# A change to a kernel

A Trainium2 kernel in raw Bass. Each change is traced through the code before it is run; then its result is given, and at the end why.

## The inputs

The reference program's inputs, by name, type and shape:

~~~text
L0_attn_x: float32 [8, 256, 256]
L0_attn_Wq: float32 [256, 2048]
L0_attn_bq: float32 [2048]
L0_attn_Wk: float32 [256, 2048]
L0_attn_bk: float32 [2048]
L0_attn_Wv: float32 [256, 2048]
L0_attn_bv: float32 [2048]
L0_attn_Wo: float32 [2048, 256]
L0_attn_bo: float32 [256]
L0_ffn_router: float32 [256, 8]
L0_ffn_w_up_gate: float32 [8, 256, 352]
L0_ffn_w_down: float32 [8, 176, 256]
L0_ffn_shared_w_up_gate: float32 [256, 1408]
L0_ffn_shared_w_down: float32 [704, 256]
~~~

## The kernel

This version passes the check below. Parts that the changes do not touch are left out, as marked.

~~~python
from contextlib import ExitStack
import concourse.bass as bass
from concourse import mybir
P = 128
F32 = mybir.dt.float32
F32R = mybir.dt.float32r
BF16 = mybir.dt.bfloat16
U32 = mybir.dt.uint32
ALU = mybir.AluOpType
ACT = mybir.ActivationFunctionType
AX_X = mybir.AxisListType.X
LN_EPS = 1e-5
MASKED = -3.0e38
CHUNK = 512
CT = CHUNK // P
CAP_FACTOR = 1.25
TOP_K = 2
D_HEAD = 128
class Split:
    def __init__(self, ctx, nc, name, shape):
        self.hi = ctx.enter_context(nc.sbuf_tensor(name + "_hi", shape, F32R))
        self.lo = ctx.enter_context(nc.sbuf_tensor(name + "_lo", shape, F32R))
# ... lines 23 to 29 left out
def sub_rounded(eng, out_lo, full, hi):
    return eng.tensor_tensor(out_lo, full, hi.bitcast(F32), ALU.subtract)
def open_at_one(eng, *sems):
    for s in sems:
        eng.nop().then_inc(s, 1)
def wait_past(eng, sem, count):
    if not (isinstance(count, int) and count <= 0):
        eng.wait_ge(sem, count)
def hold(eng, sem, value):
    eng.wait_ge(sem, value)
    eng.nop(nofuse=True)
class Consts:
    def __init__(self, ctx, nc, n_experts):
        sb = lambda name, shape, dt: ctx.enter_context(nc.sbuf_tensor(name, shape, dt))
        self.ident = sb("ident", [P, P], F32)
        self.ident_bf = sb("ident_bf", [P, P], BF16)
        self.before = sb("before", [P, P], BF16)
        self.ones = sb("ones", [P, P], BF16)
# ... lines 48 to 51 left out
        self.zeros = sb("zeros", [P, 2 * P], F32)
    def build(self, pool, sem):
        E = self.expert_id.shape[1]
# ... lines 55 to 63 left out
        pool.memset(self.zeros[:], 0.0).then_inc(sem, 1)
# ... lines 65 to 86 left out
class LayerNorm:
    def __init__(self, ctx, sems, nc, tag, D, n_xn):
        sb = lambda name, shape: ctx.enter_context(nc.sbuf_tensor(tag + name, shape, F32))
# ... lines 90 to 94 left out
        sem = lambda name: sems.new(tag + name)
# ... lines 96 to 102 left out
    def moments(self, dve, X, c):
        u = c % 2
        for a in range(CT):
            ins = dve.bn_stats(self.stats[u][:, a, :], X[:, c * CT + a, :])
        ins.then_inc(self.s_step, 1)
        dve.wait_ge(self.s_step, 3 * c + 1)
        for a in range(CT):
            ins = dve.bn_aggr(self.mean_var[u][:, a, :], self.stats[u][:, a, :])
        ins.then_inc(self.s_step, 1)
        dve.wait_ge(self.s_step, 3 * c + 2)
        dve.tensor_scalar(self.var_eps[u][:], self.mean_var[u][:, :, 1], LN_EPS, None,
                          ALU.add).then_inc(self.s_step, 1)
    def normalise(self, dve, X, c):
        u = c % 2
        if c >= len(self.xn):
            dve.wait_ge(self.s_tp, 2 * (c - len(self.xn) + 1))
        dve.wait_ge(self.s_rstd, c + 1)
        for a in range(CT):
            ins = dve.tensor_scalar(self.xn[c % len(self.xn)][:, a, :], X[:, c * CT + a, :],
                                    self.mean_var[u][:, a, 0:1], self.rstd[u][:, a:a + 1],
                                    ALU.subtract, ALU.mult)
        ins.then_inc(self.s_xn, 1)
# ... lines 125 to 136 left out
    def split_hi(self, nc, act, XT, ps, c, bank):
        for k in range(self.KD):
            act.wait_ge(self.s_tp, 2 * c + k + 1)
            b = (bank + k) * CHUNK
            nc.scalar.activation(XT.hi[:, k, c * CHUNK:(c + 1) * CHUNK], ps[:, b:b + CHUNK], ACT.Copy).then_inc(self.s_hi, 1)
    def split_lo(self, nc, dve, XT, ps, c, bank):
        for k in range(self.KD):
# ... lines 144 to 146 left out
            sub_rounded(nc.vector, XT.lo[:, k, cols], ps[:, b:b + CHUNK], XT.hi[:, k, cols]).then_inc(self.s_lo, 1)
def ffn_block(sems, nc, tag, ps, C, X, w, x_in, out, xbuf, ybuf, fill_xbuf):
    D, E = w["router"].shape
    I = w["w_down"].shape[1]
    J = w["shared_w_down"].shape[0]
    NT = X.shape[1]
    T = NT * P
    NCH = NT // CT
    KD = D // P
    CAP = -(-int(T * TOP_K * CAP_FACTOR) // E)
    ST = CAP // P
    assert CAP % P == 0 and KD == 2 and NCH % 2 == 0
    JF, JR = J // P, J % P
    NJ = JF + 1
    IR = I - P
    UPW = 2 * P + 64 + IR
# ... lines 163 to 170 stand in the diff
        ln = LayerNorm(ctx, sems, nc, tag, D, NCH)
        XT = Split(ctx, nc, tag + "xT", [P, KD, T])
        raw_up = sb("raw_up", [P, KD, 2 * J])
        raw_dn = sb("raw_down", [P, NJ, D])
        SU = Split(ctx, nc, tag + "sh_up", [P, KD, 2 * J])
        SD = Split(ctx, nc, tag + "sh_down", [P, NJ, D])
        raw_r = sb("raw_router", [P, KD, E])
        RT = sb("router", [P, KD, 64], F32R)
# ... lines 179 to 184 stand in the diff
        IX = sb("top8_ix", [P, CT, 8], U32)
        IXF = sb("expert_of", [P, TOP_K, CT])
# ... lines 187 to 193 stand in the diff
        OVER = sb("over", [P, TOP_K * CT])
# ... lines 195 to 205 stand in the diff
        WD = Split(ctx, nc, tag + "ex_down", [P, 2, D])
        XE = sb("ex_rows", [P, ST, D])
        XET = Split(ctx, nc, tag + "ex_xT", [P, KD, CAP])
        OE = sb("ex_out", [P, ST, D])
        s_const = sem("const")
        s_x = [sem(f"x{c}") for c in range(NCH)]
        s_wr = sem("w_router")
        s_wu_raw, s_wd_raw = sem("sh_up_raw"), sem("sh_down_raw")
        s_fill = sem("fill")
        s_rt = sem("router_split")
        s_su_hi, s_su_lo = sem("sh_up_hi"), sem("sh_up_lo")
        s_sd_hi, s_sd_lo = sem("sh_down_hi"), sem("sh_down_lo")
        s_ltp, s_lt, s_lgp = sem("logitsT_psum"), sem("logitsT"), sem("logits_psum")
        s_rank, s_chosen = sem("rank"), sem("chosen")
        s_carry = sem("carry")
        s_pos, s_slot = sem("pos_psum"), sem("slot")
        s_scat = [sem(f"scatter{c}") for c in range(NCH)]
        s_up = sem("up_psum")
        s_sg, s_prod, s_hhi, s_hlo = sem("silu"), sem("prod"), sem("h_hi"), sem("h_lo")
        s_dn, s_y = sem("down_psum"), sem("y")
        s_ex_pad = sem("ex_pad")
        s_ewu, s_ewd, s_xe = sem("ex_wu_raw"), sem("ex_wd_raw"), sem("ex_rows")
        s_ewu_hi, s_ewu_lo, s_ewd_hi, s_ewd_lo = sem("ex_wu_hi"), sem("ex_wu_lo"), sem("ex_wd_hi"), sem("ex_wd_lo")
        s_etp, s_ext_hi, s_ext_lo = sem("ex_xT_psum"), sem("ex_xT_hi"), sem("ex_xT_lo")
        s_eup = sem("ex_up_psum")
        s_esg, s_eprod, s_ehhi, s_ehlo = sem("ex_silu"), sem("ex_prod"), sem("ex_h_hi"), sem("ex_h_lo")
        s_edn, s_eo = sem("ex_down_psum"), sem("ex_out")
# ... lines 233 to 240 stand in the diff
        EH = [[m[:, i * CAP:(i + 1) * CAP] for i in range(2)] for m in (H.hi, H.lo)]
        hcols = lambda q: slice(q % HS * CHUNK, (q % HS + 1) * CHUNK)
        assert NJ % HS == 0 and NJ % 2 == 0 and 2 * CAP <= HS * CHUNK
        jrows = lambda q: P if q < JF else JR
# ... lines 245 to 251 stand in the diff
            tiles = [(q * 2 * P, P, 2 * (q % 2)), (q * 2 * P + P, P, 2 * (q % 2) + 1)] if q < JF else \
                    [(q * 2 * P, 2 * JR, 2 * (q % 2))]
            for col, m, b in tiles:
                for k in range(KD):
                    ins = matmul3(nc, bank(b, p=m), pair(SU, slice(None), k, slice(col, col + m)),
                                  pair(XT, slice(None), k, bass.ds(n * CHUNK, CHUNK)),
                                  k == 0, k == KD - 1)
                ins.then_inc(s_up, 1)
        def pe_down(pe, n, q):
            pe.wait_ge(s_hlo, NJ * n + q + 1)
            if q == 0:
                wait_past(pe, s_y, n)
            m = jrows(q)
            for a in range(CT):
                cols = slice(q % HS * CHUNK + a * P, q % HS * CHUNK + (a + 1) * P)
                ins = matmul3(nc, ps[:, 4 * CHUNK + a * D:4 * CHUNK + (a + 1) * D], pair(H, slice(0, m), cols),
                              pair(SD, slice(0, m), q), q == 0 and a % 2 == 0, q == NJ - 1 and a % 2 == 1,
                              skip_group_check=True)
            ins.then_inc(s_dn, 1)
        def act_silu(act, n, q):
            act.wait_ge(s_up, UPS * n + 2 * q + 1)
            wait_past(act, s_prod, NJ * n + q - 1)
            m = jrows(q)
            nc.scalar.activation(SG[0:m, q % 2, :], bank(2 * (q % 2), p=m), ACT.Silu).then_inc(s_sg, 1)
        def act_hhi(act, n, q):
            wait_past(act, s_dn, NJ * n + q - HS + 1)
            act.wait_ge(s_prod, NJ * n + q + 1)
            m = jrows(q)
            nc.scalar.activation(H.hi[0:m, hcols(q)], HF[0:m, q % 2, :], ACT.Copy).then_inc(s_hhi, 1)
        def dve_prod(dve, n, q):
            dve.wait_ge(s_sg, NJ * n + q + 1)
            dve.wait_ge(s_up, UPS * n + min(2 * q + 2, UPS))
            wait_past(dve, s_hlo, NJ * n + q - 1)
            b = 2 * (q % 2)
            up = ps[0:P, (b + 1) * CHUNK:(b + 2) * CHUNK] if q < JF else ps[JR:2 * JR, b * CHUNK:(b + 1) * CHUNK]
            m = jrows(q)
            nc.vector.tensor_tensor(HF[0:m, q % 2, :], SG[0:m, q % 2, :], up, ALU.mult).then_inc(s_prod, 1)
        def dve_hlo(dve, n, q):
            dve.wait_ge(s_hhi, NJ * n + q + 1)
            m = jrows(q)
            sub_rounded(nc.vector, H.lo[0:m, hcols(q)], HF[0:m, q % 2, :],
                        H.hi[0:m, hcols(q)]).then_inc(s_hlo, 1)
        def dve_y(dve, n):
            dve.wait_ge(s_dn, NJ * (n + 1))
# ... lines 296 to 304 stand in the diff
        @block.sync
        def _(sp):
            def load_x(c):
                if x_in is not None:
                    sp.dma_start(X[:, c * CT:(c + 1) * CT, :],
                                 x_in[c * CHUNK:(c + 1) * CHUNK, :].rearrange("(a p) d -> p a d", p=P)).then_inc(s_x[c], 16)
            load_x(0)
            sp.dma_start(raw_r[:], w["router"].rearrange("(k p) e -> p k e", p=P)).then_inc(s_wr, 16)
            load_x(1)
            for k in range(KD):
                for z in range(2):
                    src = w["shared_w_up_gate"][k * P:(k + 1) * P, z * J:(z + 1) * J]
                    sp.dma_start(raw_up[:, k, 0:2 * P * JF].rearrange("p (j z n) -> p j z n", z=2, n=P)[:, :, z, :],
                                 src[:, 0:P * JF].rearrange("p (j n) -> p j n", n=P)).then_inc(s_wu_raw, 16)
                    sp.dma_start(raw_up[:, k, 2 * P * JF + z * JR:2 * P * JF + (z + 1) * JR],
                                 src[:, P * JF:J]).then_inc(s_wu_raw, 16)
            load_x(2)
            load_x(3)
            sp.dma_start(raw_dn[:, 0:JF, :], w["shared_w_down"][0:JF * P, :].rearrange("(j p) d -> p j d", p=P)
                         ).then_inc(s_wd_raw, 16)
            sp.dma_start(raw_dn[0:JR, JF, :], w["shared_w_down"][JF * P:J, :]).then_inc(s_wd_raw, 16)
            if fill_xbuf:
                sp.wait_ge(s_const, 1)
                rows = E * CAP // P
                half = rows // 2
                for z in range(2):
                    sp.dma_start(xbuf[z * half * P:(z + 1) * half * P, :].rearrange("(p r) d -> p r d", p=P),
                                 C.zeros[:, None, :].broadcast_to([P, half, D])).then_inc(s_fill, 16)
            def load_up(e):
                src = w["w_up_gate"][bass.ds(e, 1), :, :].rearrange("a (k p) n -> p (a k) n", p=P)
                for dst, at, n in ((0, 0, P), (P, I, P), (2 * P, P, IR), (2 * P + 64, I + P, IR)):
                    sp.dma_start(raw_wu[:, :, dst:dst + n], src[:, :, at:at + n]).then_inc(s_ewu, 16)
            def load_down(e):
                src = w["w_down"][bass.ds(e, 1), :, :].rearrange("a i d -> (a i) d")
                sp.dma_start(raw_wd[:, 0, :], src[0:P, :]).then_inc(s_ewd, 16)
                sp.dma_start(raw_wd[0:IR, 1, :], src[P:I, :]).then_inc(s_ewd, 16)
            def load_rows(e):
                sp.dma_start(XE[:], xbuf[bass.ds(e * CAP, CAP), :].rearrange("(s p) d -> p s d", p=P)).then_inc(s_xe, 16)
# ... lines 343 to 345 left out
            for c in range(NCH):
                sp.wait_ge(s_scat[c], 16 * TOP_K * CT)
            load_rows(0)
            with sp.Fori(0, E - 1) as e:
# ... lines 350 to 352 left out
                sp.wait_ge(s_etp, 3 * e + 3)
                load_rows(e + 1)
                sp.wait_ge(s_ewd_hi, e + 1)
                sp.wait_ge(s_ewd_lo, e + 1)
                load_down(e + 1)
# ... lines 358 to 364 stand in the diff
                sp.wait_ge(s_out, 48)
        @block.gpsimd
        def _(pool):
            open_at_one(pool, s_oe_free)
            if fill_xbuf:
                C.build(pool, s_const)
# ... lines 371 to 373 left out
            ln.inverse_root(nc.gpsimd, C, 0)
            ln.inverse_root(nc.gpsimd, C, 1)
            ln.inverse_root(nc.gpsimd, C, 2)
            if fill_xbuf:
                pool.wait_ge(s_fill, 32)
            for c in range(NCH):
                pool.wait_ge(s_slot, 1 + 5 * c + 5)
                for k in range(TOP_K):
                    for a in range(CT):
                        z = k * CT + a
                        nc.gpsimd.indirect_dma_start(
                            out=xbuf, out_offset=bass.IndirectOffsetOnAxis(ap=SCI[c][:, z:z + 1], axis=0),
                            in_=ln.xn[c][:, a, :], in_offset=None,
                            bounds_check=E * CAP - 1, oob_is_err=False).then_inc(s_scat[c], 16)
                if c == 0:
                    ln.inverse_root(nc.gpsimd, C, 3)
# ... lines 390 to 410 stand in the diff
            def split_hi(dst, src):
                return nc.scalar.activation(dst, src, ACT.Copy)
            def up_hi(g):
                act.wait_ge(s_wu_raw, 16 * 4 * KD)
                split_hi(SU.hi[:, :, up_cols(g)], raw_up[:, :, up_cols(g)]).then_inc(s_su_hi, 1)
            def logits(c):
                act.wait_ge(s_ltp, c + 1)
                nc.scalar.activation(LT[:, c % 2, :], bank(LTB[c], p=64), ACT.Copy).then_inc(s_lt, 1)
            ln.split_hi(nc, act, XT, ps, 0, TPB[0])
            ln.split_hi(nc, act, XT, ps, 1, TPB[1])
            up_hi(0)
# ... lines 422 to 444 stand in the diff
                split_hi(WU.hi[:], raw_wu[:]).then_inc(s_ewu_hi, 1)
            def weights_down(e):
                act.wait_ge(s_ewd, 32 * (e + 1))
                act.wait_ge(s_edn, 1 + ST * e)
                split_hi(WD.hi[:], raw_wd[:]).then_inc(s_ewd_hi, 1)
            def rows(e):
                for g, (s0, ns) in enumerate(TG):
                    act.wait_ge(s_etp, 3 * e + g + 1)
                    src = bank(4 + g, ns * D).rearrange("p (s k t) -> p k s t", k=KD, t=P)
                    dst = XET.hi[:, :, s0 * P:(s0 + ns) * P].rearrange("p k (s t) -> p k s t", t=P)
                    split_hi(dst, src).then_inc(s_ext_hi, 1)
            def silu(e, z):
                m = P if z % 2 == 0 else IR
                act.wait_ge(s_eup, 1 + 6 * e + (1, 3, 4, 6)[z])
                act.wait_ge(s_eprod, 1 + 4 * e + max(z - 1, 0))
                nc.scalar.activation(SG[0:m, z % 2, 0:HALF], bank((0, 2, 3, 1)[z], HALF, m), ACT.Silu).then_inc(s_esg, 1)
            def h_hi(e, z):
# ... lines 462 to 464 left out
                act.wait_ge(s_eprod, 1 + 4 * e + z + 1)
                cols = slice((z // 2) * HALF, (z // 2 + 1) * HALF)
                split_hi(EH[0][z % 2][0:m, cols], HF[0:m, z % 2, 0:HALF]).then_inc(s_ehhi, 1)
# ... lines 468 to 473 left out
            def outs(e):
                act.wait_ge(s_oe_free, 1 + e)
                for s in range(ST):
                    act.wait_ge(s_edn, 1 + ST * e + s + 1)
                    nc.scalar.activation(OE[:, s, :], bank(7 - 4 * (s % 2), D), ACT.Copy).then_inc(s_eo, 1)
                act.wait_ge(s_eo, 1 + ST * (e + 1))
                act.dma_start(ybuf[bass.ds(e * CAP, CAP), :].rearrange("(s p) d -> p s d", p=P), OE[:]).then_inc(s_ybuf, 16)
# ... lines 481 to 483 left out
            with act.Fori(0, E - 1) as e:
                hidden(e)
                rows(e + 1)
                weights_up(e + 1)
                outs(e)
                weights_down(e + 1)
# ... lines 490 to 511 stand in the diff
                ln.moments(nc.vector, X, c)
            def up_lo(g):
                dve.wait_ge(s_su_hi, g + 1)
                sub_rounded(nc.vector, SU.lo[:, :, up_cols(g)], raw_up[:, :, up_cols(g)], SU.hi[:, :, up_cols(g)]
                            ).then_inc(s_su_lo, 1)
            def rank(c, u):
# ... lines 518 to 520 left out
                hold(dve, s_rank, 6 * c + 1)
# ... lines 522 to 524 left out
                hold(dve, s_rank, 6 * c + 2)
# ... lines 526 to 530 left out
                nc.vector.tensor_copy(IXF[:], IX[:, :, 0:TOP_K].rearrange("p a k -> p k a")).then_inc(s_rank, 1)
                dve.wait_ge(s_rank, 6 * c + 4)
                ixf = IXF[:].rearrange("p k a -> p (k a)")
                nc.vector.tensor_scalar(BASE[u][:], ixf, float(CAP), None, ALU.mult)
                nc.vector.tensor_tensor(OH[u][:], C.expert_id[:, None, :].broadcast_to([P, TOP_K * CT, E]),
                                        ixf[:, :, None].broadcast_to([P, TOP_K * CT, E]), ALU.is_equal).then_inc(s_rank, 1)
                dve.wait_ge(s_rank, 6 * c + 5)
                nc.vector.tensor_tensor(M[u][:], OH[u][:, 0:CT, :], OH[u][:, CT:2 * CT, :], ALU.add).then_inc(s_chosen, 1)
                dve.wait_ge(s_chosen, c + 1)
# ... lines 540 to 547 stand in the diff
                nc.vector.tensor_tensor(POS[:].rearrange("p (k a) e -> p k a e", a=CT),
                                        OH[u][:].rearrange("p (k a) e -> p k a e", a=CT),
                                        pos[:, None, :, :].broadcast_to([P, TOP_K, CT, E]), ALU.mult).then_inc(s_slot, 1)
                dve.wait_ge(s_slot, 1 + 5 * c + 1)
                nc.vector.tensor_reduce(PK[:], POS[:], AX_X, ALU.add).then_inc(s_slot, 1)
                dve.wait_ge(s_slot, 1 + 5 * c + 2)
                nc.vector.tensor_scalar(OVER[:], PK[:], float(CAP), float(NOSLOT), ALU.is_ge, ALU.mult)
                nc.vector.tensor_scalar(VALID[:, c, :], PK[:], float(CAP), None, ALU.is_lt)
                nc.vector.scalar_tensor_tensor(out=SLOT[:], in0=PK[:], scalar=float(CAP - 1), in1=BASE[u][:],
                                               op0=ALU.min, op1=ALU.add).then_inc(s_slot, 1)
                dve.wait_ge(s_slot, 1 + 5 * c + 3)
                nc.vector.tensor_copy(GIX[:, c, :], SLOT[:]).then_inc(s_slot, 1)
                nc.vector.tensor_tensor(SCI[c][:], SLOT[:], OVER[:], ALU.add).then_inc(s_slot, 1)
            moments(0)
# ... lines 562 to 602 stand in the diff
            dve_y(dve, 1)
            gap = GAP[:].rearrange("p c a -> p (c a)")
            inv = LG[:].rearrange("p a e -> p (a e)")[:, 0:NT]
            dve.wait_ge(s_exp, 1)
            nc.vector.tensor_scalar(inv, gap, 1.0, None, ALU.add).then_inc(s_cw, 1)
            dve.wait_ge(s_cw, 1)
            nc.vector.reciprocal(inv, inv).then_inc(s_cw, 1)
            dve.wait_ge(s_cw, 2)
            inv_c = inv.rearrange("p (c a) -> p c a", a=CT)
            nc.vector.scalar_tensor_tensor(out=CW[:, :, 0:CT], in0=inv_c, scalar=0.5, in1=VALID[:, :, 0:CT],
                                           op0=ALU.mult, op1=ALU.mult)
            nc.vector.tensor_tensor(gap, gap, inv, ALU.mult).then_inc(s_cw, 1)
            dve.wait_ge(s_cw, 3)
            nc.vector.scalar_tensor_tensor(out=CW[:, :, CT:2 * CT], in0=GAP[:], scalar=0.5, in1=VALID[:, :, CT:2 * CT],
                                           op0=ALU.mult, op1=ALU.mult).then_inc(s_cw, 1)
            def weights_up(e):
                dve.wait_ge(s_ewu_hi, e + 1)
                sub_rounded(nc.vector, WU.lo[:], raw_wu[:], WU.hi[:]).then_inc(s_ewu_lo, 1)
            def weights_down(e):
                dve.wait_ge(s_ewd_hi, e + 1)
                sub_rounded(nc.vector, WD.lo[:], raw_wd[:], WD.hi[:]).then_inc(s_ewd_lo, 1)
            def rows(e):
                for g, (s0, ns) in enumerate(TG):
                    dve.wait_ge(s_ext_hi, 3 * e + g + 1)
                    for k in range(KD):
                        src = bank(4 + g, ns * D).rearrange("p (s k t) -> p k s t", k=KD, t=P)[:, k]
                        cols = slice(s0 * P, (s0 + ns) * P)
                        hi = XET.hi[:, k, cols].rearrange("p (s t) -> p s t", t=P)
                        ins = sub_rounded(nc.vector, XET.lo[:, k, cols].rearrange("p (s t) -> p s t", t=P), src, hi)
                    ins.then_inc(s_ext_lo, 1)
            def prod(e, z):
# ... lines 634 to 637 left out
                dve.wait_ge(s_ehlo, 1 + 4 * e + max(z - 1, 0))
                b, p0 = ((1, 0), (2, 64), (0, 0), (1, 64))[z]
                nc.vector.tensor_tensor(HF[0:m, z % 2, 0:HALF], SG[0:m, z % 2, 0:HALF],
                                        ps[p0:p0 + m, b * CHUNK:b * CHUNK + HALF], ALU.mult).then_inc(s_eprod, 1)
            def h_lo(e, z):
                m = P if z % 2 == 0 else IR
                cols = slice((z // 2) * HALF, (z // 2 + 1) * HALF)
                dve.wait_ge(s_ehhi, 1 + 4 * e + z + 1)
                sub_rounded(nc.vector, EH[1][z % 2][0:m, cols], HF[0:m, z % 2, 0:HALF],
                            EH[0][z % 2][0:m, cols]).then_inc(s_ehlo, 1)
# ... lines 648 to 654 left out
            weights_down(0)
            rows(0)
            with dve.Fori(0, E - 1) as e:
                hidden(e)
                rows(e + 1)
# ... lines 660 to 687 stand in the diff
            def logitsT(c):
                pe.wait_ge(ln.s_lo, 2 * c + 2)
                for k in range(KD):
                    for z, m in enumerate((XT.hi, XT.lo)):
                        ins = nc.tensor.matmul(bank(LTB[c], p=64), RT[:, k, :], m[:, k, c * CHUNK:(c + 1) * CHUNK],
                                               start=(k == 0 and z == 0), stop=(k == KD - 1 and z == 1))
                ins.then_inc(s_ltp, 1)
            def logits(c):
                pe.wait_ge(s_lt, c + 1)
                for a in range(CT):
                    at = LGB[c] * CHUNK + a * E
                    ins = nc.tensor.matmul(ps[:, at:at + E], LT[:, c % 2, a * P:(a + 1) * P], C.fold[:], start=True, stop=True)
                ins.then_inc(s_lgp, 1)
            def positions(c):
                pe.wait_ge(s_chosen, c + 1)
                pe.wait_ge(s_rank, 6 * min(c, 1) + 1)
                if c:
                    pe.wait_ge(s_carry, c)
                u = c % 2
                for a in range(CT):
                    at = POB[c] * CHUNK + a * E
                    o = ps[:, at:at + E]
# ... lines 710 to 716 stand in the diff
                pe.wait_ge(s_const, 3)
            ln.transpose(nc, pe, C, ps, 0, TPB[0])
            ln.transpose(nc, pe, C, ps, 1, TPB[1])
            logitsT(0)
            logitsT(1)
            logits(0)
            logits(1)
            def slot(k, n, q):
# ... lines 725 to 756 stand in the diff
                pe_down(pe, 1, q)
            def transposes(e):
                pe.wait_ge(s_xe, 16 * (e + 1))
                pe.wait_ge(s_ext_lo, 1 + 3 * e)
                for g, (s0, ns) in enumerate(TG):
                    for s in range(ns):
                        for k in range(KD):
                            at = (4 + g) * CHUNK + s * D + k * P
                            ins = nc.tensor.transpose(ps[:, at:at + P], XE[:, s0 + s, k * P:(k + 1) * P], C.ident[:])
                    ins.then_inc(s_etp, 1)
            def up(e):
                pe.wait_ge(s_ewu_lo, e + 1)
                pe.wait_ge(s_ext_lo, 1 + 3 * e + 3)
                for z, (col, m, b) in enumerate([(0, P, 0), (P, P, 1), (2 * P, 64 + IR, 2),
                                                 (0, P, 3), (P, P, 0), (2 * P, 64 + IR, 1)]):
                    h = z // 3
                    pe.wait_ge(s_eprod, 1 + 4 * e + (1 if z >= 4 else 0))
                    if z == 3:
                        pe.wait_ge(s_eo, 1 + ST * e)
                    for k in range(KD):
                        ins = matmul3(nc, bank(b, HALF, m), pair(WU, slice(None), k, slice(col, col + m)),
                                      pair(XET, slice(None), k, slice(h * HALF, (h + 1) * HALF)), k == 0, k == KD - 1)
# ... lines 779 to 786 stand in the diff
                        ins = matmul3(nc, o, (EH[0][i][0:m, s * P:(s + 1) * P], EH[1][i][0:m, s * P:(s + 1) * P]),
                                      pair(WD, slice(0, m), i), i == 0, i == 1)
                    ins.then_inc(s_edn, 1)
            pe.wait_ge(s_prod, 2 * NJ)
            pe.wait_ge(s_y, 2)
            pe.wait_ge(s_slot, 1 + 5 * NCH)
            transposes(0)
            with pe.Fori(0, E - 1) as e:
                up(e)
                transposes(e + 1)
                down(e)
            up(E - 1)
# ... lines 799 to 811 stand in the diff
    NB, S = io["L0_attn_x"].shape[0:2]
    NH = HD // D_HEAD
    KD = D // P
    HG = 4
    NG = NH // HG
    NPAIR = NB // 2
    NIT = NG * NPAIR
    GW = HG * D_HEAD
    NCH = T // CHUNK
    SCALE = 1.0 / float(D_HEAD) ** 0.5
    assert 2 * S == CHUNK == GW and S == 2 * P and KD == 2 and NCH == NPAIR and D == 2 * P
    with ExitStack() as ctx:
        sb = lambda name, shape, dt=F32: ctx.enter_context(nc.sbuf_tensor(tag + name, shape, dt))
        sem = lambda name: sems.new(tag + name)
        ln = LayerNorm(ctx, sems, nc, tag, D, 2)
        XT = Split(ctx, nc, tag + "xT", [P, KD, T])
# ... lines 828 to 830 left out
        RO = sb("raw_o", [P, HG, D])
# ... lines 832 to 835 left out
        WO = Split(ctx, nc, tag + "wo", [P, HG, D])
        BIAS = sb("bias", [P, 3, NH])
        BROW = sb("bias_rows", [3 * NH, P])
        BO = sb("bo", [P, D])
# ... lines 840 to 890 left out
        def _(sp):
# ... lines 892 to 915 left out
            sp.dma_start(BO[:], io["L0_attn_bo"][None, :].broadcast_to([P, D])).then_inc(s_bias, 16)
# ... lines 917 to 919 left out
            sp.wait_ge(ln.s_lo, 2)
            sp.wait_ge(ln.s_hi, 2)
            load_pair(0)
            def pairs(g, n):
                with sp.Fori(0, n) as p:
                    sp.wait_ge(s_pr, value_tile(NPAIR * g + p) + CT)
                    sp.wait_ge(ln.s_lo, 2 * NCH)
# ... lines 927 to 939 left out
        def _(pool):
            def split(dst_hi, dst_lo, raw, sem, count):
                nc.gpsimd.tensor_copy(dst_hi, raw).then_inc(sem, 1)
                pool.wait_ge(sem, count + 1)
                sub_rounded(nc.gpsimd, dst_lo, raw, dst_hi).then_inc(sem, 1)
# ... lines 945 to 953 left out
            def norms(n, u):
                for b in range(2):
                    hold(pool, s_rs, 2 * n + b + 1)
                    for t, cols in enumerate((slice(0, P), slice(P, 3 * P))):
                        nc.gpsimd.tensor_scalar(PR[:, u, b, cols], PR[:, u, b, cols], RS[:, u, b, t:t + 1], None,
                                                ALU.mult).then_inc(s_norm, 1)
            for i in range(NCH // 2):
# ... lines 961 to 966 left out
                for u in range(2):
                    c = 2 * i + u
                    pool.wait_ge(s_bias, 64)
                    pool.wait_ge(ln.s_xn, c + 1)
                    x = X[:, c * CT:(c + 1) * CT, :]
                    nc.gpsimd.tensor_tensor(x, x, BO[:, None, :].broadcast_to([P, CT, D]), ALU.add).then_inc(s_bo, 1)
            split_o(0, 0)
            def group(g, last):
                n0 = HG * NPAIR * g
                for j in range(HG):
                    norms(n0 + j, j % 2)
                    if j:
                        pool.wait_ge(s_eh, HG + n0 + j - HG + 1)
# ... lines 980 to 997 left out
        def _(act):
# ... lines 999 to 1019 left out
            def keys(m, b, h):
                hold(act, s_pr, m + 1)
                nc.scalar.activation(K.hi[:], bank(b), ACT.Identity, bias=BIAS[:, 1, bass.ds(h, 1)]).then_inc(s_pr_hi, 1)
# ... lines 1023 to 1026 left out
            def head(m, b, h):
                hold(act, s_pr, m + 1)
                nc.scalar.activation(O.hi[:], bank(b), ACT.Identity, bias=BIAS[:, 2, bass.ds(h, 1)]).then_inc(s_pr_hi, 1)
# ... lines 1030 to 1060 left out
        def _(dve):
# ... lines 1062 to 1076 left out
            def weightsT(n):
                for b in range(2):
                    dve.wait_ge(s_pt_hi, 2 * n + b + 1)
                    sub_rounded(nc.vector, PT.lo[:, b, :], bank(TB[b], 3 * P), PT.hi[:, b, :]).then_inc(s_pt_lo, 1)
            def maxes(n):
# ... lines 1082 to 1087 left out
                nc.vector.tensor_scalar(NM[:], MX[:, :, 0:2], -SCALE, None, ALU.mult).then_inc(s_nm, 1)
# ... lines 1089 to 1092 left out
            def biased_lo(m, lo, b, bias, hi):
                dve.wait_ge(s_pr_hi, m + 1)
                nc.vector.scalar_tensor_tensor(out=lo, in0=bank(b), scalar=bias, in1=hi.bitcast(F32),
                                               op0=ALU.add, op1=ALU.subtract).then_inc(s_pr_lo, 1)
            def query_bias(it, r):
# ... lines 1098 to 1101 left out
                nc.vector.tensor_tensor(QF[:, r % 2, :].rearrange("p (c t) -> p c t", c=QC),
                                        bank(bank_of(query_tile(0) + r)).rearrange("p (c t) -> p c t", c=QC),
                                        BIAS[:, 0, r * QC:(r + 1) * QC, None].broadcast_to([P, QC, CHUNK // QC]),
                                        ALU.add).then_inc(s_qf, 1)
            def queries(it):
                query_bias(it, 0)
                for r in range(NQ):
# ... lines 1109 to 1111 left out
                    sub_rounded(nc.vector, q_cols(Q.lo, r), q_full(r), q_cols(Q.hi, r)).then_inc(s_pr_lo, 1)
            def head(m, b, h):
                biased_lo(m, O.lo[:], b, BIAS[:, 2, bass.ds(h, 1)], O.hi[:])
            def values(it):
                for a in range(CT):
                    dve.wait_ge(s_pr_hi, value_tile(it) + a + 1)
                    sub_rounded(nc.vector, V.lo[:, a, :], bank(bank_of(value_tile(0) + a)), V.hi[:, a, :]).then_inc(s_pr_lo, 1)
            def add_y(it):
                if isinstance(it, int) and it == 0:
                    dve.wait_ge(s_bo, NCH)
                dve.wait_ge(s_eh, HG + HG * (it + 1))
                x = X[:, bass.ds((it % NPAIR) * CT, CT), :].rearrange("p c d -> p (c d)")
                nc.vector.tensor_tensor(x, x, ps[:, YB * CHUNK:(YB + 2) * CHUNK], ALU.add).then_inc(s_ya, 1)
# ... lines 1125 to 1157 left out
        def _(pe):
            open_at_one(pe, *[s_eh] * HG)
            pe.wait_ge(s_bias, 64)
            nc.tensor.transpose(bank(TB[0], 3 * NH), BROW[:], C.ident[0:3 * NH, 0:3 * NH]).then_inc(s_bt, 1)
            for i in range(NCH // 2):
                for u in range(2):
                    if i:
                        pe.wait_ge(ln.s_lo, 2 * (2 * i + u) - 2)
# ... lines 1166 to 1270 left out
            pe.wait_ge(ln.s_lo, 2 * NCH)
# ... lines 1272 to 1283 left out
def macaron(nc, io, out):
    x = io["L0_attn_x"].rearrange("b t d -> (b t) d")
    T, D = x.shape
    w = {k: io["L0_ffn_" + k] for k in ("router", "w_up_gate", "w_down", "shared_w_up_gate", "shared_w_down")}
    E = w["router"].shape[1]
    CAP = -(-int(T * TOP_K * CAP_FACTOR) // E)
    o = out.rearrange("b t d -> (b t) d")
    xbuf = nc.dram_tensor("expert_in", (E * CAP, D), F32, kind="Internal").ap()
    ybuf = nc.dram_tensor("expert_out", (E * CAP, D), F32, kind="Internal").ap()
    with ExitStack() as ctx:
        ps = ctx.enter_context(nc.psum_tensor("ps", [P, 8 * CHUNK], F32))
        X = ctx.enter_context(nc.sbuf_tensor("x", [P, T // P, D], F32))
        C = Consts(ctx, nc, E)
        first_sems = Sems(nc)
        ffn_block(first_sems, nc, "f1_", ps, C, X, w, x, None, xbuf, ybuf, True)
# ... lines 1299 to 1319 left out
~~~

## The check

Each version is built for the chip and then run in the instruction-level simulator with its race detector on. The run must end, and the outputs must be finite and agree with the reference within bounds. A version can fail by a data race, a semaphore race, a deadlock, NaN or inf, wrong values, a read of memory that it has not written, or a refusal by the build. The simulator fills memory that was never written with NaN and refuses most reads of bytes that still belong to an earlier tile.

## Change 1, to the kernel above

~~~diff
--- before.py
+++ after.py
@@ -163,8 +163,9 @@
     HALF = CAP // 2
     NOSLOT = 4 * E * CAP
     UPS = 2 * NJ - 1
+    GB = 8
     HS = 3
-    SUG = 3
+    SUG = NJ // 2
     with ExitStack() as ctx:
         sb = lambda name, shape, dt=F32: ctx.enter_context(nc.sbuf_tensor(tag + name, shape, dt))
         sem = lambda name: sems.new(tag + name)
@@ -179,6 +180,7 @@
         H = Split(ctx, nc, tag + "hidden", [P, HS * CHUNK])
         SG = sb("silu", [P, 2, CHUNK])
         HF = sb("prod", [P, 2, CHUNK])
+        SILU0 = sb("silu_of_0", [P, 1])
         LT = sb("logitsT", [64, 2, CHUNK])
         LG = sb("logits", [P, CT, E])
         TOP = sb("top8", [P, CT, 8])
@@ -187,7 +189,7 @@
         OH = [sb(f"onehot{u}", [P, TOP_K * CT, E]) for u in range(2)]
         BASE = [sb(f"slot_base{u}", [P, TOP_K * CT]) for u in range(2)]
         M = [sb(f"chosen{u}", [P, CT, E], BF16) for u in range(2)]
-        CARRY = [sb(f"carry{u}", [P, E], BF16) for u in range(2)]
+        CARRY = [sb(f"carry{c}", [P, E], BF16) for c in range(NCH)]
         MS = sb("chosen_sum", [P, E])
         PK = sb("pos", [P, TOP_K * CT])
         POS = sb("onehot_pos", [P, TOP_K * CT, E])
@@ -195,11 +197,10 @@
         SLOT = sb("slot", [P, TOP_K * CT])
         SCI = [sb(f"scatter_ix{c}", [P, TOP_K * CT], U32) for c in range(NCH)]
         GIX = sb("gather_ix_all", [P, NCH, TOP_K * CT], U32)
-        GS = sb("gather_ix", [P, 4, TOP_K], U32)
         VALID = sb("valid", [P, NCH, TOP_K * CT])
         GAP = sb("gap", [P, NCH, CT])
         CW = sb("combine_w", [P, NCH, TOP_K * CT])
-        G = sb("gathered", [P, 4, TOP_K, D])
+        G = sb("gathered", [P, GB, TOP_K, D])
         raw_wu = sb("raw_wu", [P, KD, UPW])
         raw_wd = sb("raw_wd", [P, 2, D])
         WU = Split(ctx, nc, tag + "ex_up", [P, KD, UPW])
@@ -233,8 +234,7 @@
         s_ybuf = sem("ybuf")
         s_oe_free = sem("oe_free")
         s_exp, s_cw = sem("gap_exp"), sem("combine_w")
-        s_gix = sem("gather_ix")
-        s_gat = [sem(f"gather{s}") for s in range(4)]
+        s_gat = [sem(f"gather{s}") for s in range(GB)]
         s_comb = sem("combined")
         s_out = sem("out")
         bank = lambda b, n=CHUNK, p=P: ps[0:p, b * CHUNK:b * CHUNK + n]
@@ -245,7 +245,7 @@
         TG = [(0, 2), (2, 2), (4, 1)]
         assert ST == 5
         TPB, LTB, LGB, POB = (6, 4, 6, 6), (6, 4, 6, 6), (7, 5, 7, 7), (6, 7, 6, 6)
-        upc = 2 * J // SUG + (-(2 * J // SUG)) % P
+        upc = 2 * P * 2
         assert NCH == 4 and 2 * NJ >= 12
         def pe_up(pe, n, q):
             wait_past(pe, s_prod, NJ * n + q - 1)
@@ -296,9 +296,9 @@
             x = X[:, bass.ds(n * CT, CT), :].rearrange("p c d -> p (c d)")
             nc.vector.scalar_tensor_tensor(out=x, in0=ps[:, 4 * CHUNK:6 * CHUNK], scalar=0.5, in1=x,
                                            op0=ALU.mult, op1=ALU.add).then_inc(s_y, 1)
-        def at_slot(engine_slot):
+        def at_slot(engine_slot, n0=0):
             for k in range(2 * NJ):
-                engine_slot(k, k // NJ, k % NJ)
+                engine_slot(k, n0 + k // NJ, k % NJ)
         def up_cols(g):
             return slice(g * upc, min((g + 1) * upc, 2 * J))
         block = ctx.enter_context(nc.Block())
@@ -358,7 +358,7 @@
             if out is not None:
                 dst = out.rearrange("(c p) d -> p c d", p=P)
                 for t0, t1 in ((0, NT // 2), (NT // 2, NT - CT), (NT - CT, NT)):
-                    sp.wait_ge(s_comb, 1 + 2 * t1)
+                    sp.wait_ge(s_comb, 2 * t1)
                     if t1 == NT:
                         sp.wait_ge(s_y, NCH)
                     sp.dma_start(dst[:, t0:t1, :], X[:, t0:t1, :]).then_inc(s_out, 16)
@@ -390,21 +390,13 @@
             with pool.Fori(0, E) as e:
                 pool.wait_ge(s_ybuf, 16 * (e + 1))
                 pool.nop().then_inc(s_oe_free, 1)
-            def gather(j, r):
-                t = (NT // 2) * j + r
-                s = r % 4
-                hold(pool, s_comb, 1 + (2 * (NT // 2) * j if r < 4 else 2 * (t - 3)))
-                c = (NCH // 2) * j + r // CT
-                nc.gpsimd.tensor_copy(GS[:, s, :], GIX[:, bass.ds(c, 1), r % CT::CT]).then_inc(s_gix, 1)
-                hold(pool, s_gix, t + 1)
+            for t in range(NT):
+                wait_past(pool, s_comb, 2 * (t - GB + 1))
                 for k in range(TOP_K):
                     nc.gpsimd.indirect_dma_start(
-                        out=G[:, s, k, :], out_offset=None, in_=ybuf,
-                        in_offset=bass.IndirectOffsetOnAxis(ap=GS[:, s, k:k + 1], axis=0),
-                        bounds_check=E * CAP - 1, oob_is_err=True).then_inc(s_gat[s], 16)
-            with pool.Fori(0, NCH // 2) as j:
-                for r in range(NT // 2):
-                    gather(j, r)
+                        out=G[:, t % GB, k, :], out_offset=None, in_=ybuf,
+                        in_offset=bass.IndirectOffsetOnAxis(ap=GIX[:, t // CT, k * CT + t % CT:k * CT + t % CT + 1], axis=0),
+                        bounds_check=E * CAP - 1, oob_is_err=True).then_inc(s_gat[t % GB], 16)
         @block.scalar
         def _(act):
             open_at_one(act, s_eo, s_ehhi)
@@ -422,23 +414,25 @@
             logits(0)
             logits(1)
             up_hi(1)
-            up_hi(2)
-            act.wait_ge(s_wd_raw, 32)
-            split_hi(SD.hi[:, 0:JF, :], raw_dn[:, 0:JF, :]).then_inc(s_sd_hi, 1)
-            split_hi(SD.hi[0:JR, JF, :], raw_dn[0:JR, JF, :]).then_inc(s_sd_hi, 1)
             def slot(k, n, q):
                 act_silu(act, n, q)
-                if k in (3, 6):
-                    logits({3: 2, 6: 3}[k])
+                if k == 0:
+                    up_hi(2)
+                    act.wait_ge(s_wd_raw, 32)
+                    split_hi(SD.hi[:, 0:JF, :], raw_dn[:, 0:JF, :]).then_inc(s_sd_hi, 1)
+                    split_hi(SD.hi[0:JR, JF, :], raw_dn[0:JR, JF, :]).then_inc(s_sd_hi, 1)
+                if k in (4, 7):
+                    logits({4: 2, 7: 3}[k])
                 if k:
                     act_hhi(act, (k - 1) // NJ, (k - 1) % NJ)
-                if k in (2, 5):
-                    c = {2: 2, 5: 3}[k]
+                if k in (3, 6):
+                    c = {3: 2, 6: 3}[k]
                     ln.split_hi(nc, act, XT, ps, c, TPB[c])
             at_slot(slot)
             act_hhi(act, 1, NJ - 1)
             act.wait_ge(s_slot, 1 + 5 * NCH)
             nc.scalar.activation(GAP[:], GAP[:], ACT.Exp).then_inc(s_exp, 1)
+            nc.scalar.activation(SILU0[:], C.zeros[:, 0:1], ACT.Silu)
             def weights_up(e):
                 act.wait_ge(s_ewu, 64 * (e + 1))
                 act.wait_ge(s_eup, 1 + 6 * e)
@@ -490,22 +484,15 @@
             hidden(E - 1)
             outs(E - 1)
             act.wait_ge(s_edn, 1 + ST * E)
-            with act.Fori(NCH // 2, NCH) as n:
-                for q in range(NJ):
-                    act_silu(act, n, q)
-                    if q:
-                        act_hhi(act, n, q - 1)
-                act_hhi(act, n, NJ - 1)
+            def late_slot(k, n, q):
+                act_silu(act, n, q)
+                if k:
+                    act_hhi(act, 2 + (k - 1) // NJ, (k - 1) % NJ)
+            at_slot(late_slot, 2)
+            act_hhi(act, NCH - 1, NJ - 1)
         @block.vector
         def _(dve):
-            open_at_one(dve, s_eprod, s_ehlo, s_ext_lo, s_slot, s_comb)
-            nc.vector.memset(RT[:].bitcast(F32), 0.0)
-            nc.vector.memset(CARRY[0][:], 0.0).then_inc(s_rt, 1)
-            dve.wait_ge(s_rt, 1)
-            dve.wait_ge(s_wr, 16)
-            nc.vector.tensor_copy(RT[:, :, 0:E], raw_r[:]).then_inc(s_rt, 1)
-            dve.wait_ge(s_rt, 2)
-            sub_rounded(nc.vector, RT[:, :, 32:32 + E], raw_r[:], RT[:, :, 0:E]).then_inc(s_rt, 1)
+            open_at_one(dve, s_eprod, s_ehlo, s_ext_lo, s_slot)
             def moments(c):
                 if x_in is not None:
                     dve.wait_ge(s_x[c], 16)
@@ -540,8 +527,7 @@
                 nc.vector.tensor_reduce(MS[:], M[u][:].rearrange("p a e -> p e a"), AX_X, ALU.add).then_inc(s_rank, 1)
                 if c < NCH - 1:
                     dve.wait_ge(s_rank, 6 * c + 6)
-                    wait_past(dve, s_pos, c)
-                    nc.vector.tensor_tensor(CARRY[(c + 1) % 2][:], CARRY[u][:], MS[:], ALU.add).then_inc(s_carry, 1)
+                    nc.vector.tensor_tensor(CARRY[c + 1][:], CARRY[c][:], MS[:], ALU.add).then_inc(s_carry, 1)
             def slots(c, u):
                 dve.wait_ge(s_pos, c + 1)
                 pos = bank(POB[c], CT * E).rearrange("p (a e) -> p a e", e=E)
@@ -562,41 +548,51 @@
             moments(1)
             ln.normalise(nc.vector, X, 0)
             ln.normalise(nc.vector, X, 1)
+            nc.vector.memset(RT[:].bitcast(F32), 0.0)
+            nc.vector.memset(CARRY[0][:], 0.0).then_inc(s_rt, 1)
+            dve.wait_ge(s_rt, 1)
+            dve.wait_ge(s_wr, 16)
+            nc.vector.tensor_copy(RT[:, :, 0:E], raw_r[:]).then_inc(s_rt, 1)
+            dve.wait_ge(s_rt, 2)
+            sub_rounded(nc.vector, RT[:, :, 32:32 + E], raw_r[:], RT[:, :, 0:E]).then_inc(s_rt, 1)
             ln.split_lo(nc, dve, XT, ps, 0, TPB[0])
             ln.split_lo(nc, dve, XT, ps, 1, TPB[1])
             up_lo(0)
             rank(0, 0)
             rank(1, 1)
             up_lo(1)
-            up_lo(2)
-            moments(2)
-            dve.wait_ge(s_sd_hi, 2)
-            sub_rounded(nc.vector, SD.lo[:, 0:JF, :], raw_dn[:, 0:JF, :], SD.hi[:, 0:JF, :]).then_inc(s_sd_lo, 1)
-            sub_rounded(nc.vector, SD.lo[0:JR, JF, :], raw_dn[0:JR, JF, :], SD.hi[0:JR, JF, :]).then_inc(s_sd_lo, 1)
+            def down_lo():
+                dve.wait_ge(s_sd_hi, 2)
+                sub_rounded(nc.vector, SD.lo[:, 0:JF, :], raw_dn[:, 0:JF, :], SD.hi[:, 0:JF, :]).then_inc(s_sd_lo, 1)
+                sub_rounded(nc.vector, SD.lo[0:JR, JF, :], raw_dn[0:JR, JF, :], SD.hi[0:JR, JF, :]).then_inc(s_sd_lo, 1)
             def slot(k, n, q):
-                if k == 4:
+                if k == 5:
                     rank(2, 0)
-                elif k == 5:
+                elif k == 6:
                     slots(2, 0)
-                elif k == 6:
+                elif k == 7:
                     ln.split_lo(nc, dve, XT, ps, 3, TPB[3])
-                elif k == 7:
+                elif k == 8:
+                    dve_y(dve, 0)
                     rank(3, 1)
-                elif k == NJ + 2:
-                    dve_y(dve, 0)
+                elif k == 9:
                     slots(3, 1)
                 dve_prod(dve, n, q)
                 if k:
                     dve_hlo(dve, (k - 1) // NJ, (k - 1) % NJ)
                 if k == 0:
-                    ln.normalise(nc.vector, X, 2)
+                    up_lo(2)
                 elif k == 1:
                     slots(0, 0)
                     slots(1, 1)
+                    down_lo()
+                    moments(2)
                 elif k == 2:
+                    ln.normalise(nc.vector, X, 2)
+                elif k == 3:
                     ln.split_lo(nc, dve, XT, ps, 2, TPB[2])
                     moments(3)
-                elif k == 3:
+                elif k == 4:
                     ln.normalise(nc.vector, X, 3)
             at_slot(slot)
             dve_hlo(dve, 1, NJ - 1)
@@ -660,28 +656,32 @@
                 weights_up(e + 1)
                 weights_down(e + 1)
             hidden(E - 1)
-            def combine(j, r):
-                t, s = (NT // 2) * j + r, r % 4
-                c = (NCH // 2) * j + r // CT
-                x = X[:, bass.ds(t, 1), :]
-                dve.wait_ge(s_gat[s], 32 * (2 * j + r // 4 + 1))
-                dve.wait_ge(s_y, NCH // 2 + j)
+            def combine(tiles):
                 for k in range(TOP_K):
-                    dve.wait_ge(s_comb, 1 + 2 * t + k)
-                    nc.vector.scalar_tensor_tensor(out=x, in0=G[:, s, k, :], scalar=CW[:, bass.ds(c, 1), k * CT + r % CT],
-                                                   in1=x, op0=ALU.mult, op1=ALU.add).then_inc(s_comb, 1)
-            with dve.Fori(0, NCH // 2) as j:
-                n = NCH // 2 + j
-                for q in range(NJ):
-                    dve_prod(dve, n, q)
-                    if q:
-                        dve_hlo(dve, n, q - 1)
-                    if q >= 2:
-                        combine(j, 2 * (q - 2))
-                        combine(j, 2 * (q - 2) + 1)
-                dve_hlo(dve, n, NJ - 1)
-                dve.wait_ge(s_comb, 1 + NT * (j + 1))
-                dve_y(dve, n)
+                    for t in tiles:
+                        if k == 0:
+                            dve.wait_ge(s_gat[t % GB], 32 * (t // GB + 1))
+                            if t // CT < NCH - 1:
+                                dve.wait_ge(s_y, t // CT + 1)
+                        else:
+                            dve.wait_ge(s_comb, 2 * tiles[0] + tiles.index(t) + 1)
+                        x = X[:, t, :]
+                        nc.vector.scalar_tensor_tensor(out=x, in0=G[:, t % GB, k, :], in1=x, op0=ALU.mult, op1=ALU.add,
+                                                       scalar=CW[:, t // CT, k * CT + t % CT:k * CT + t % CT + 1]
+                                                       ).then_inc(s_comb, 1)
+            def late_slot(k, n, q):
+                dve_prod(dve, n, q)
+                if k:
+                    dve_hlo(dve, 2 + (k - 1) // NJ, (k - 1) % NJ)
+                if k == NJ + 1:
+                    dve_y(dve, 2)
+                if 3 <= k < 11:
+                    combine((2 * (k - 3), 2 * (k - 3) + 1))
+            dve.wait_ge(s_cw, 4)
+            at_slot(late_slot, 2)
+            dve_hlo(dve, NCH - 1, NJ - 1)
+            dve.wait_ge(s_comb, 2 * NT)
+            dve_y(dve, NCH - 1)
         @block.tensor
         def _(pe):
             open_at_one(pe, s_edn, s_eup)
@@ -710,7 +710,7 @@
                     nc.tensor.matmul(o, C.before[:], M[u][:, a, :], start=True, stop=False)
                     for b in range(a):
                         nc.tensor.matmul(o, C.ones[:], M[u][:, b, :], start=False, stop=False)
-                    ins = nc.tensor.matmul(o, C.ones[:], CARRY[u][:], start=False, stop=True)
+                    ins = nc.tensor.matmul(o, C.ones[:], CARRY[c][:], start=False, stop=True)
                 ins.then_inc(s_pos, 1)
             pe.wait_ge(s_rt, 3)
             if fill_xbuf:
@@ -725,32 +725,32 @@
                 if q in (0, 2, 4) and n == 0:
                     pe.wait_ge(s_su_lo, q // 2 + 1)
                 pe_up(pe, n, q)
-                if k == 2:
+                if k == 3:
                     pe.wait_ge(s_slot, 1 + 6)
                     ln.transpose(nc, pe, C, ps, 2, TPB[2])
-                elif k == 3:
+                elif k == 4:
                     logitsT(2)
-                elif k == 6:
+                elif k == 7:
                     logitsT(3)
                 if k == 2:
                     pe.wait_ge(s_sd_lo, 2)
                     pe.wait_ge(s_rank, 6 + 1)
                 if k >= 2:
                     pe_down(pe, (k - 2) // NJ, (k - 2) % NJ)
-                if k == 1:
+                if k == 0:
                     positions(0)
                     positions(1)
-                elif k == 3:
+                elif k == 4:
                     logits(2)
-                elif k == 4:
+                elif k == 5:
                     positions(2)
-                elif k == 5:
+                elif k == 6:
                     pe.wait_ge(s_slot, 1 + 11)
                     pe.wait_ge(s_rank, 6 * 2 + 1)
                     ln.transpose(nc, pe, C, ps, 3, TPB[3])
-                elif k == 6:
+                elif k == 7:
                     logits(3)
-                elif k == 7:
+                elif k == 8:
                     positions(3)
             at_slot(slot)
             for q in range(NJ - 2, NJ):
@@ -779,8 +779,11 @@
                     ins.then_inc(s_eup, 1)
             def down(e):
                 pe.wait_ge(s_ewd_lo, e + 1)
-                pe.wait_ge(s_ehlo, 1 + 4 * e + 4)
                 for s in range(ST):
+                    if s == 0:
+                        pe.wait_ge(s_ehlo, 1 + 4 * e + 2)
+                    elif (s + 1) * P > HALF >= s * P:
+                        pe.wait_ge(s_ehlo, 1 + 4 * e + 4)
                     pe.wait_ge(s_eo, 1 + ST * e + max(s - 1, 0))
                     o = bank(7 - 4 * (s % 2), D)
                     for i, m in enumerate((P, IR)):
@@ -799,13 +802,13 @@
             down(E - 1)
             pe.wait_ge(s_eo, 1 + ST * E)
             pe.wait_ge(s_eprod, 1 + 4 * E)
-            with pe.Fori(NCH // 2, NCH) as n:
-                for q in range(NJ):
-                    pe_up(pe, n, q)
-                    if q >= 2:
-                        pe_down(pe, n, q - 2)
-                for q in range(NJ - 2, NJ):
-                    pe_down(pe, n, q)
+            def late_slot(k, n, q):
+                pe_up(pe, n, q)
+                if k >= 2:
+                    pe_down(pe, 2 + (k - 2) // NJ, (k - 2) % NJ)
+            at_slot(late_slot, 2)
+            for q in range(NJ - 2, NJ):
+                pe_down(pe, NCH - 1, q)
 def attention_block(sems, nc, tag, ps, C, X, io):
     T, D = X.shape[1] * P, X.shape[2]
     HD = io["L0_attn_Wq"].shape[1]
~~~

### Trace

1. The diff, in order.
 - Constants: `GB = 8`, `SUG = NJ // 2`, `upc = 2 * P * 2`.
 - Buffers: `SILU0` is added, `CARRY` becomes one tile per chunk, `GS` goes, and `G` grows from 4 to 8 slots. `s_gat` becomes GB semaphores and `s_gix` goes.
 - `at_slot` takes `n0`. SP waits `s_comb` at `2 * t1`.
 - Pool: the gather loop is unrolled over t and reads `GIX` directly, with a new `s_comb` wait.
 - ACT: `up_hi(2)` and the SD split move into slot 0, and logits and `split_hi` move one slot later. A Silu of zeros is added, and the late loop is unrolled.
 - DVE: `s_comb` is no longer opened, the RT block moves, the `s_pos` wait before CARRY goes, slots shift, and `combine` works in pairs.
 - PE: `CARRY[c]` is read, slots shift, `down` waits in two parts, and the late loop is unrolled.

2. Constants. `NJ % 3 == 0`, `NJ % 2 == 0`, `2 * NJ >= 12` and the slot numbers suit NJ = 6, so SUG is 3 as before. JF = 5. `ps[JR:2 * JR]` with `2 * JR` ≤ 128 suggests JR = 64 and J = 704, so 2J = 1408. The old upc was 469 rounded up to 512, and the new one is 512. Groups 0 to 2 still match q = 0, 2, 4. UPS is 11, NT is 16, ST is 5, CAP is 640 and HALF is 320.

3. Space. G goes from 8 KiB to 16 KiB per partition; the rest is small. The total cannot be formed from the printed lines.

4. CARRY without `wait_past(dve, s_pos, c)`. Each CARRY tile is now written once. positions(c) waits `s_carry` ≥ c, so its tile is ready. The removed wait also guarded M[u], which rank(2) overwrites after positions(0) reads it. DVE slot 1 runs `slots(0, 0)` and `slots(1, 1)`, which wait `s_pos` ≥ 1 and ≥ 2, ahead of rank(2) in slot 5 and rank(3) in slot 8. That keeps M ordered.

5. Does the shifted schedule deadlock?
 - PE slot 0 runs positions(0) and (1), which need rank(0) and rank(1); DVE runs both before its slots.
 - PE slot 2 waits `s_sd_lo` 2. `down_lo` is in DVE slot 1, fed by ACT slot 0.
 - PE slot 3 waits `s_slot` 7 (DVE slot 1) and transposes chunk 2, normalised in DVE slot 2.
 - PE slot 4: logitsT(2) needs `s_lo` 6, from DVE slot 3 after ACT's `split_hi` in slot 3. logits(2) needs ACT slot 4, whose silu needs only `pe_up(0,4)`.
 - rank(2) in DVE slot 5 feeds positions(2) in PE slot 5, and slots(2) in DVE slot 6 frees transpose(3) in PE slot 6.
 - split_lo(3) in DVE slot 7 feeds logitsT(3) in PE slot 7.
 - dve_y(0) in DVE slot 8 needs `s_dn` 6, from PE slot 7, and releases `pe_down(1,0)` in PE slot 8. rank(3) then feeds positions(3), and slots(3) runs in slot 9.

 No cycle appears.

6. PSUM reuse in that schedule. positions(0) writes bank 6 after `s_lt`, and positions(1) writes bank 7 after `s_rank` 7. Transpose(2) on banks 6 and 7 follows `s_slot` 7, at which both position banks have been read. Transpose(3) follows `s_slot` 12 and `s_rank` 13. These reuses are ordered by the waits printed.

7. SILU0 reads `C.zeros`, which the pool memsets. PE waits `s_const` 3, DVE waits PE's `s_pos`, and ACT waits `s_slot` 21 before the read. Written and ordered; nobody reads SILU0.

8. `down` in two parts. h_lo(0) and h_lo(1) fill columns 0..319. s = 0 and 1 need columns 0..255. s = 2 satisfies 384 > 320 >= 256 and waits for 4. s = 1 writes bank 3 (7 − 4), which silu(e,2) reads; whether h_lo(e,1) implies that read depends on the order in `hidden`, in lines left out. Left open.

9. Combine's own X order. For tiles (0, 1) the increments come in this order: count 1 is k=0 t=0, count 2 is k=0 t=1, count 3 is k=1 t=0, count 4 is k=1 t=1. The k=1 waits are 1 and 2, which cover the X write of the same tile. dve_y(2) in slot 7 precedes tiles 8 and 9, and dve_y(3) follows `s_comb` 32. X is in order. `s_cw` reaches 4 through four printed increments, so CW is ready.

10. Gathers refill G slots; is each slot drained when its refill starts? The pool runs `wait_past(pool, s_comb, 2 * (t - GB + 1))`. t = 0..7 pass with no wait. t = 8 goes to slot 0 and waits `s_comb` ≥ 2. That number means "tile 0 has both its additions" only if increments come tile by tile. By step 9, count 2 is k=0 of t=0 and k=0 of t=1. The instruction reading `G[:, 0, 1, :]` is count 3. So after count 2 the pool may issue its two DMAs, the second with `out=G[:, 0, 1, :]`, while DVE's k=1 t=0 is still to read those bytes.

11. Does another line close this? DVE's k=1 t=0 waits only `s_comb` ≥ 1, and the `s_gat[0]` wait at 32 is for the earlier gather. The pool has no other wait in the loop. Its k=0 gather before the k=1 gather orders nothing on DVE. The Trainium skill's account of the DMA engines leaves the completion semaphore as the ordering a kernel author has, and none here links count 3 to the gather.

12. Other trips. t = 9 waits 4: both parts of tile 1 are done, clean. t = 10 waits 6: counts 5 and 6 are k=0 of tiles 2 and 3, and the read of `G[:, 2, 1, :]` is count 7, exposed again. t = 14 waits 14, while the k=1 read of tile 6 is count 15. Every even t from 8 to 14 is exposed, odd ones are not.

13. Weighing. The schedule, banks and CARRY hold as printed, and bank 3 in `down` is undecided. The refill of an even G slot is unordered with the k=1 read of the tile it replaces, on every schedule, since no semaphore relates them. In time the read often wins, so values may well come out right, but the race detector should report a gather's write against a DVE read of G. The forecast is a data race.

Verdict before the run: it fails with a data race (chance of passing: 4 in 100).

### Result

The version failed with a data race.

~~~text
RaceCondition: Single-core race (core 0)
WRITE(f1_gathered) without proper synchronization with prior op READ(f1_gathered) which is DVE instruction #329, but this WRITE is only synchronized with DVE instructions through #328. The current op is SDMA packets on SWDGE queue 0 (qPoolDynamic) engines 0,1,2,3,4,5,6,7,8,9,10,11,12,13,14,15 (#49 on engine 0).
Prior Instruction I-1229 : DVE TensorScalarPtr wait:S[f1_combined]>=1 out=[dt.float32@x_set:[[4096, 128], [1, 256]]] in=[dt.float32@f1_gathered_set+256:[[4096, 128], [1, 256]], dt.float32@f1_combine_w_set+4:[[32, 128], [1, 1]], dt.float32@x_set:[[4096, 128], [1, 256]]] op0=AluOpType.mult reverse0=False op1=AluOpType.add reverse1=False apply_transpose=False is_tensor_scalar_addr=False is_scalar_tensor_tensor=True is_tensor_tensor_scan=False negate_second_output=False  update:S[f1_combined]++1
Current Instruction I-346 :  PL DMACopy out=[dt.float32@f1_gathered_set+256:[[4096, 128], [1, 256]]] in=[dt.float32@expert_out_set:[[256, 5120], [1, 256]], dt.uint32@f1_gather_ix_all_set+20:[[32, 128], [1, 1]], R[Pool_val_5119_344]] queue=qPoolDynamic mode=Copy oob_is_err=True cce_op=AluOpType.bypass single_packet=False ant_dge_precooked=False  update:S[f1_gather0]+=16
~~~

## Trying a fix

Steps 10 and 12 found this: I-346, the k=1 gather of t = 8, overwrites `G[:, 0, 1, :]`, covered through #328 (count 2) but not #329 (count 3). Even refills need one count more; changing the pool's wait keeps the paired `combine`.

~~~diff
--- before.py
+++ after.py
@@ -392,5 +392,5 @@
                 pool.nop().then_inc(s_oe_free, 1)
             for t in range(NT):
-                wait_past(pool, s_comb, 2 * (t - GB + 1))
+                wait_past(pool, s_comb, 2 * (t - GB + 1) + 1 - t % 2)
                 for k in range(TOP_K):
                     nc.gpsimd.indirect_dma_start(
~~~

Even t from 8 to 14 now wait 3, 7, 11 and 15, the k=1 reads of tiles 0, 2, 4 and 6; odd t keep 4 to 16. Tiles 0 to 7 were gathered earlier, so no cycle forms, and t below 8 still skips the wait. SP's 16, 24 and 32 end on whole pairs. The remaining risk is a fault hidden in the late slots or in the second FFN block. A pass is likely. Chance of passing: 88 in 100.

The patched version passed the check.

The run confirms that the version with one changed wait passes; it was not run on a chip. The patch cures the fault: even refills wait for the k=1 read of the tile they replace, odd ones keep their counts. It keeps the eight slots, the unrolled gathers and the paired `combine`. The wait stands before both gathers of a tile, so the k=0 gather of an even refill is held for the added count too, although only the k=1 gather needs it.

## Why change 1 failed

A count on a shared semaphore stands for a finished tile only in the order in which the increments are made, and a refill has to be ordered after the last read of its slot, here by waiting for that read's count. The kernel before the change made both increments of a tile before the next tile's, so its count per tile held.

The rule comes from the code's counts; the Trainium skill (DMA: Bandwidth & Descriptors) says that DMA engines wait on no semaphore themselves, so the pool's wait before it issues the gather is what must hold the refill back. On a chip nothing in the failing version orders the two, so a late read could take tile 8's row; whether timing exposes it is not run.

The trace in hindsight. The forecast of a data race was right. Steps 10 to 12 decided it and hold. One clause of step 5 is false: the silu of ACT slot 4 does not need only `pe_up(0,4)`, since `act_silu` also waits `s_prod` ≥ 3, which DVE slot 2 supplies; the finding of no cycle stands. Step 8 left bank 3 open because the order in `hidden` is in lines left out, and step 2 took NJ and JR by inference. The patched version passed with the same `down` waits, schedule and CARRY tiles, which bears out the findings of steps 4 to 8 for the simulator only.

To carry over. When a loop that increments a shared counter is reordered from item by item to pair by pair, recompute what each waited count means for the buffer slot being refilled, including the last reader of that slot.
